# A change to a kernel

A Trainium2 kernel in raw Bass. Each change is traced through the code before it is run; then its result is given, and at the end why.

## The inputs

From the reference program:

~~~python
kernel_name = 'mk_flamingo_gated_d1_seqx_r4_c4e83a'
~~~

The reference program's inputs, by name, type and shape:

~~~text
x: float32 [8, 512, 256]
ctx_1024: float32 [8, 512, 256]
g_xattn: float32 [1]
g_ffn: float32 [1]
L0_xattn_Wq: float32 [256, 256]
L0_xattn_Wk: float32 [256, 256]
L0_xattn_Wv: float32 [256, 256]
L0_xattn_Wo: float32 [256, 256]
L0_ffn_Wg: float32 [256, 8]
L0_ffn_bg: float32 [8]
L0_ffn_W1: float32 [8, 256, 256]
L0_ffn_b1: float32 [8, 256]
L0_ffn_W2: float32 [8, 256, 256]
L0_ffn_b2: float32 [8, 256]
~~~

## The kernel

This version passes the check below. Parts that the changes do not touch are left out, as marked.

~~~python
from contextlib import ExitStack
import concourse.bass as bass
from concourse import mybir
ALU = mybir.AluOpType
ACT = mybir.ActivationFunctionType
AX = mybir.AxisListType
F32 = mybir.dt.float32
BF16 = mybir.dt.bfloat16
I32 = mybir.dt.int32
U32 = mybir.dt.uint32
P = 128
D = 256
KC = D // P
H = 16
EPS = 1e-5
T8 = 8
E = 8
DE = D + E
RING = 8
OUT = 8
EARLY = 2 * RING
SPREAD = 16 * T8
WARM = 7
LATE = 16 * (E // 2) * 3
W1 = KC * D + KC
W1_RING = 4
CAPPED = "an expert in the table is a count of at most E entries, capped at E - 1 where the table is made"
AHEAD = 3
YL_ORDER = (0, 2, 1)
TAB_TURNS = (EARLY // W1_RING - 2, 6)
MEAN, RSTD, TOK = D + E, D + E + 1, D + E + 2
ROW = D + E + 4
C_ID, C_TRI, C_REV, C_BASE, C_TRI8 = 0, P, 2 * P, 2 * P + 8, 2 * P + 16
C_TOK = C_TRI8 + 64
C_NUM = C_TOK + 32
C_BLK = C_NUM + E * 32
C_END = C_BLK + 2
def wait(eng, sem, value):
    if isinstance(value, int) and value <= 0:
        return
    eng.wait_ge(sem, value)
def wait_apart(eng, sem, value, passed):
    if isinstance(value, int) and value <= 0:
        return
    eng.wait_ge(sem, value)
    eng.sem_inc(passed, 1)
class Steps:
    def __init__(self, eng, sem, call, per_call):
        self.eng, self.sem, self.base, self.per, self.at = eng, sem, call * per_call, per_call, 0
    def then(self, ins, passed=None):
        ins.then_inc(self.sem, 1)
        self.at += 1
        assert self.at <= self.per
        if passed is None:
            self.eng.wait_ge(self.sem, self.base + self.at)
        else:
            wait_apart(self.eng, self.sem, self.base + self.at, passed)
def flamingo_block(nc, x, x_t, ctx_t, g_x, g_f, w_kv, w_qg, w_o, wo_t, bg, w1b, w2, b2, consts, out):
    tokens = x.shape[0]
    tiles = tokens // P
    pairs = tiles // 2
    region = P + tokens
    blocks = tiles + E - 1
    last_pair = pairs - 1
    last_batch = pairs // 2 - 1
    early_tiles = 2 * (last_pair - 3)
    assert EARLY * P <= early_tiles * P - E * (P - 1)
    x_v = x.rearrange("(p j) d -> p j d", p=P)
    rows = nc.dram_tensor("routed_rows", (E * region, ROW), F32).ap()
    with ExitStack() as stack:
        def sb(name, shape, dt=F32):
            return stack.enter_context(nc.sbuf_tensor("sb_" + name, shape, dt))
        def ps(name, shape):
            return stack.enter_context(nc.psum_tensor("ps_" + name, shape, F32))
        def sem(name):
            return stack.enter_context(nc.semaphore(name))
        cst = sb("cst", [P, C_END])
        wkv = sb("wkv", [P, 2, KC, D])
        wqg = sb("wqg", [P, KC, DE])
        wqg_c = sb("wqg_c", [P, KC, DE])
        wog = sb("wog", [P, KC, DE])
        mean_w = sb("mean_w", [P, P])
        bg_sb = sb("bg", [P, E])
        w2_sb = sb("w2", [P, E, KC, D])
        wo_sb = w2_sb[:, 0]
        b2_sb = sb("b2", [P, E, D])
        gates = sb("gates", [P, 2])
        tg = sb("tg", [P, 2])
        gelu_0 = sb("gelu_0", [P, 2])
        tri = sb("tri", [P, P], BF16)
        ones = sb("ones", [P, P], BF16)
        neg_half = sb("neg_half", [P, 2])
        x_sb = sb("x", [P, tiles, DE])
        ct = [sb(f"ct_{i}", [P, KC, 2, P]) for i in range(2)]
        xt = [sb(f"xt_{i}", [P, KC, 2, P]) for i in range(2)]
        st = sb("st", [P, 2, 6])
        mv = sb("mv", [P, 2, 2])
        ve = sb("ve", [P, 2])
        rstd = sb("rstd", [P, 2])
        q_n = sb("q_n", [P, 2, D])
        y_q = sb("y_q", [P, 16, 3, H])
        y_k = [sb(f"y_k_{i}", [P, 32 * H]) for i in range(2)]
        y_v = [sb(f"y_v_{i}", [P, 32 * H]) for i in range(2)]
        kb = [sb(f"kb_{i}", [P, T8, 32 * H]) for i in range(2)]
        vb = [sb(f"vb_{i}", [P, T8, 32 * H]) for i in range(2)]
        mx = sb("mx", [P, 32])
        pe_x = sb("pe_x", [P, 512])
        sm = sb("sm", [P, 32])
        rs = sb("rs", [P, 32])
        rt = sb("rt", [P, 32])
        at = sb("at", [P, 16, 3, H])
# ... lines 112 to 149 left out
        spare = wkv[:].rearrange("p v k c -> p (v k c)")
        xb = [sb(f"xb_{i}", [P, ROW])[:] for i in range(RING - 3)] + [spare[:, ROW * i:ROW * (i + 1)] for i in range(3)]
        xbn = [ct[0][:, i].rearrange("p s t -> p (s t)") for i in range(2)]
        xbt = [ct[1][:, i] for i in range(2)]
# ... lines 154 to 161 left out
        to = ps("to", [P, 512])
# ... lines 163 to 166 left out
        y_ps = [av[:, 0:D], to[:, 0:D]]
        y_last = [(y_ps[(blocks - 1) % 2][:, 0:P], 0, P), (h_ps[blocks % 2][:, 0:P], P, D)]
        lap_ps = qo[:, 960:992]
        def rows_of(j):
            return xs[j // 2][:, 2 * (j % 2):2 * (j % 2) + 2, :]
        def row_numbers(m):
            first = 4 if isinstance(m, int) and m == last_batch else 0
            return pos_i[:, first:first + 4]
        def rank_ps(m, first, end):
            bank = av if isinstance(m, int) and m == last_batch - 1 else qo[:, 448:512]
            return bank[:, first:end]
        cst_in, gate_in, late_in = sem("cst_in"), sem("gate_in"), sem("late_in")
# ... lines 179 to 203 left out
        pos_step, rank_read, pos_done = sem("pos_step"), sem("rank_read"), sem("pos_done")
        routed = sem("routed")
        pad_in = sem("pad_in")
        tab_step, tab_done, turned = sem("tab_step"), sem("tab_done"), sem("turned")
        left_done, taken_step, lap_step = sem("left_done"), sem("taken_step"), sem("lap_step")
        lap_done, lap_spread = sem("lap_done"), sem("lap_spread")
        xb_in = [sem(f"xb_in{i}") for i in range(RING)]
        w1_done = sem("w1_done")
        xbn_done, xbt_done, xbt_out = sem("xbn_done"), sem("xbt_done"), sem("xbt_out")
        h_done, gelu_done = sem("h_done"), sem("gelu_done")
        y_done, yb_done, yf_done, yl_done = sem("y_done"), sem("yb_done"), sem("yf_done"), sem("yl_done")
        stored = [sem(f"stored{i}") for i in range(OUT)]
        ident = cst[:, C_ID:C_ID + P]
        block = stack.enter_context(nc.Block(no_gpsimd_drain=True))
# ... lines 218 to 228 left out
        def has(k, shift):
            return not isinstance(k, int) or 0 <= k + shift < pairs
        def block_slots(eng, slot, skew, first=EARLY):
            with eng.Fori(first // RING, blocks // RING) as turn:
                for q in range(RING):
                    slot(RING * turn + q, q, turn)
            for b in range(blocks - blocks % RING, blocks + skew):
                slot(b, b % RING, b // RING)
        def divide(eng, n):
            eng.wait_ge(om_done, n + 1)
            eng.wait_ge(rt_done, n + 1)
            wait(eng, ot_done, n)
            eng.tensor_tensor(cn[:].rearrange("p u h i -> p h u i"), om[:].rearrange("p h (u i) -> p h u i", u=2),
                              rt[:].rearrange("p (u i) -> p u i", u=2).unsqueeze(1).broadcast_to([P, H, 2, H]),
                              ALU.mult).then_inc(cn_done, 1)
        def landed(sems, q, t, ahead, count):
            return sems[(q + ahead) % 2], count * (t + (q + ahead) // 2 + 1)
        def load_x(eng, n, i, count):
            wait(eng, x_in[i], count)
            eng.dma_start(x_sb[:, bass.ds(2 * n, 2), 0:D], x_v[:, bass.ds(2 * n, 2), :]).then_inc(x_in[i], 16)
        def load_ct(eng, n, i):
            wait(eng, kv_done, n - 1 if not isinstance(n, int) or n > 1 else 0)
            eng.dma_start(ct[i][:].rearrange("p a b c -> p (a b c)"),
                          ctx_t[bass.ds(n, 1)].rearrange("a p f -> p (a f)")).then_inc(ct_in[i], 16)
        def load_xt(eng, n, i):
            wait(eng, q_done, n - 1 if not isinstance(n, int) or n > 1 else 0)
            eng.dma_start(xt[i][:].rearrange("p a b c -> p (a b c)"),
                          x_t[bass.ds(n, 1)].rearrange("a p f -> p (a f)")).then_inc(xt_in[i], 16)
        def spread_k(eng, n, i, blocks_of):
            eng.wait_ge(yk_out, n + 1)
            for t in blocks_of:
                eng.dma_start(kb[i][H * t:H * t + H, t, :], y_k[i][H * t:H * t + H, :]).then_inc(kb_in[i], 16)
        def spread_v(eng, n, i, blocks_of):
            wait(eng, av_done, n - 1 if not isinstance(n, int) or n > 1 else 0)
            eng.wait_ge(yv_out, n + 1)
            for t in blocks_of:
# ... lines 265 to 267 left out
        def _(sp):
            def late_w2(e):
                sp.dma_start(w2_sb[:, bass.ds(e, 2)], w2[:, bass.ds(e, 2)]).then_inc(late_in, 16)
            def late_w1(e):
                sp.dma_start(w1_all[:, bass.ds(e, 2), :], w1b.rearrange("e p f -> p e f")[:, bass.ds(e, 2)]).then_inc(late_in, 16)
            def late_b2(e):
                sp.dma_start(b2_sb[:, bass.ds(e, 2), :].rearrange("p e d -> p (e d)"),
                             b2.rearrange("(e d) -> e d", d=D)[bass.ds(e, 2)].rearrange("e d -> (e d)").partition_broadcast(P)).then_inc(late_in, 16)
                sp.dma_start(rows.rearrange("(e r) w -> r e w", e=E)[0:P, bass.ds(e, 2)],
                             pad_row[:].unsqueeze(1).broadcast_to([P, 2, ROW])).then_inc(pad_in, 16)
# ... lines 278 to 292 left out
            def slot(k, q):
                spread_k(sp, k + 2, q, range(T8))
                spread_v(sp, k + 2, q, range(T8))
# ... lines 296 to 308 left out
            def fetch(b, q, turn):
                row = sp.value_load(tab[0:1, 0, bass.ds(b, 1)], min_val=0, max_val=(E - 1) * region + tokens)
                wait(sp, yf_done, b - RING + 1)
                sp.dma_start(xb[q], rows[bass.ds(row, P), :]).then_inc(xb_in[q], 16)
            sp.wait_ge(tab_done, TAB_TURNS[0])
            sp.wait_ge(routed, 32 * (last_pair - 3))
            for b in range(EARLY):
                fetch(b, b % RING, b // RING)
            sp.wait_ge(tab_done, sum(TAB_TURNS))
            sp.wait_ge(routed, 32 * pairs)
            sp.wait_ge(pad_in, 16 * E // 2)
            block_slots(sp, fetch, 0)
            for i in range(OUT):
                sp.wait_ge(stored[i], 16 * ((blocks + OUT - 1 - i) // OUT))
        @block.tensor
        def _(pe):
# ... lines 325 to 354 left out
            def project_q(n, i):
                wait(pe, qn_done, n)
                wait(pe, res_step, 3 * (n - 3) + 1 if not isinstance(n, int) or n > 2 else 0)
                project_264(xt[i], wqg_c, qo, q_done)
            def project_q_last():
                pe.wait_ge(xt_in[1], 16 * (pairs // 2))
                pe.wait_ge(yk_out, pairs)
                pe.wait_ge(yv_out, pairs)
                project_264(xt[1], wqg_c, pr, q_done)
# ... lines 364 to 391 left out
            def transpose_o(n):
                pe.wait_ge(cn_done, n + 1)
                wait(pe, ot_out, n)
                if isinstance(n, int) and n == 0:
                    pe.wait_ge(wog_ok, 1)
                for kc in range(KC):
# ... lines 398 to 402 left out
            def project_o(n):
                pe.wait_ge(ot_out, n + 1)
                pe.wait_ge(qn_done, n + 3)
                if isinstance(n, int) and n == 0:
                    pe.wait_ge(wog_ok, 1)
                project_264(ot, wog, qo, wo_done)
            def project_o_13(s):
                if s == 0:
                    pe.wait_ge(ot_out, last_pair - 1)
                    pe.wait_ge(res_step, 3 * (last_pair - 3) + 1)
                project_264(ot, wog, qo, wo_done, (s,))
# ... lines 414 to 423 left out
            def ranks(m):
                pe.wait_ge(oh_done, m + 1)
                if isinstance(m, int) and m == last_batch - 1:
                    pe.wait_ge(om_done, pairs)
                pe.matmul(rank_ps(m, 0, 5 * E), lhsT=tri[:], rhs=oh_b[:].rearrange("p s e -> p (s e)"), start=True, stop=False)
                for s in range(4):
                    last = pe.matmul(rank_ps(m, (s + 1) * E, 5 * E), lhsT=ones[:],
                                     rhs=oh_b[:, s].unsqueeze(1).broadcast_to([P, 4 - s, E]), start=False, stop=(s == 3))
                last.then_inc(rank_done, 1)
            def slot(k, q, t):
# ... lines 434 to 448 left out
                if has(k, -1):
                    project_o(k - 1)
                if q == 1 and has(k, -3):
                    ranks(t - 1)
                if isinstance(k, int) and k == 0:
                    wo_gates()
                pe.wait_ge(*landed(vb_in, q, t, 0, SPREAD))
# ... lines 456 to 463 left out
            def warm():
                pe.wait_ge(const_step, 1)
                for _ in range(WARM):
                    pe.matmul(av[:, 0:P], lhsT=mean_w[:], rhs=mean_w[:], start=True, stop=True)
            def pre():
                warm()
                project_first_k()
                pe.wait_ge(wq_in, 16)
                for kc in range(KC):
                    last = pe.matmul(qo[:, 0:DE], lhsT=mean_w[:], rhs=wqg[:, kc, :], start=(kc == 0), stop=(kc == KC - 1))
                last.then_inc(mean_done, 1)
                pe.wait_ge(wkv_in[1], 16)
                project_first_v(0)
                pe.wait_ge(wqg_ok, 1)
                pe.wait_ge(xt_in[0], 16)
                project_q(0, 0)
                project_first_v(1)
                pe.wait_ge(ct_in[1], 16)
                pe.wait_ge(yk_out, 1)
                project_kv(1, 1, 0)
                pe.wait_ge(yv_out, 1)
                project_kv(1, 1, 1)
                pe.wait_ge(cst_in, 16)
                pe.wait_ge(zero_ok, 1)
            def end():
                n = last_pair - 1
                pe.wait_ge(kb_in[0], SPREAD * (pairs // 2))
                scores(n, 0)
                project_q_last()
                transpose_o(n - 1)
                transpose_a(n)
                project_o_13(0)
                pe.wait_ge(vb_in[0], SPREAD * (pairs // 2))
                values(n, 0)
                pe.wait_ge(kb_in[1], SPREAD * (pairs // 2))
                scores(n + 1, 1)
                transpose_o(n)
                project_o_13(1)
                project_o_14(0)
                transpose_a(n + 1)
                project_o_14(1)
                pe.wait_ge(vb_in[1], SPREAD * (pairs // 2))
                values(n + 1, 1)
                pe.wait_ge(late_in, LATE)
                pe.wait_ge(tab_done, TAB_TURNS[0])
                transpose_b(0, 0)
                transpose_b(1, 1)
                layer1(0, 0, 0)
                transpose_o(n + 1)
                layer1(1, 1, 0)
                transpose_b(2, 0)
                project_o_15(0)
                ranks(last_batch - 1)
                project_o_15(1)
                layer2(0, 0)
                transpose_b(3, 1)
            def transpose_b(b, i):
                pe.wait_ge(xbn_done, b + 1)
                wait(pe, xbt_out, b - 1)
                if isinstance(b, int) and b == 0:
                    pe.wait_ge(res_step, 3 * (last_pair - 1) + 1)
                for kc in range(KC):
                    last = pe.transpose(x_t_ps[i][:, kc * P:(kc + 1) * P], xbn[i][:, kc * P:(kc + 1) * P], ident)
                last.then_inc(xbt_done, 1)
            def layer1(b, q, turn):
                i = q % 2
                pe.wait_ge(xbt_out, b + 1)
                pe.wait_ge(w1_done, b + 1)
                wait(pe, gelu_done, b - 1)
                for ic in range(KC):
                    for kc in range(KC):
                        last = pe.matmul(h_ps[i][:, ic * P:(ic + 1) * P],
                                         lhsT=w1_sb[q % W1_RING][:, kc * D + ic * P:kc * D + (ic + 1) * P],
                                         rhs=xbt[i][:, kc, :], start=(kc == 0), stop=(kc == KC - 1))
                last.then_inc(h_done, 1)
            def layer2(b, i):
                ex = pe.value_load(tab[0:1, 1, bass.ds(b, 1)], min_val=0, max_val=E - 1)
                pe.wait_ge(gelu_done, b + 1)
                if isinstance(b, int) and b > blocks - AHEAD + 1:
                    pe.wait_ge(yf_done, b - 1)
                else:
                    wait(pe, yb_done, b - 1)
                if isinstance(b, int) and b == 0:
                    pe.wait_ge(rank_read, 2 * last_batch)
                if isinstance(b, int) and b == 1:
                    pe.wait_ge(ot_out, pairs)
                parts = y_last if isinstance(b, int) and b == blocks - 1 else [(y_ps[i], 0, D)]
                for dst, first, end in parts:
                    for ic in range(KC):
                        last = pe.matmul(dst, lhsT=ht[i][:, ic, :],
                                         rhs=w2_sb[:, bass.ds(ex, 1), ic, first:end].rearrange("p a d -> p (a d)"),
                                         start=(ic == 0), stop=(ic == KC - 1))
                    last.then_inc(y_done, 1)
            def expert_slot(b, q, turn):
                i = q % 2
                known = isinstance(b, int)
                if not known or b < blocks:
                    layer1(b, q, turn)
                if not known or b > 0:
                    layer2(b - 1, 1 - i)
                if not known or b + 2 < blocks:
                    transpose_b(b + 2, i)
            slots(pe, pre, slot, end)
            for b in range(2, EARLY):
                if b == 5:
                    layer1(5, 5, 0)
                    layer2(4, 0)
                    pe.wait_ge(res_step, 3 * last_pair + 1)
                    ranks(last_batch)
                    transpose_b(7, 1)
                else:
                    expert_slot(b, b % RING, b // RING)
                if b == RING + 6:
                    pe.wait_ge(lap_done, 1)
                    pe.matmul(lap_ps, lhsT=ones[:], rhs=lap_d[:], start=True, stop=True).then_inc(lap_spread, 1)
            block_slots(pe, expert_slot, 1)
        @block.scalar
        def _(act):
            def scale_q(n, src=qo):
                act.wait_ge(q_done, n + 1)
                act.wait_ge(ln_pow, n + 1)
                wait(act, yq_out, n)
                act.copy(x_sb[:, bass.ds(2 * n, 2), D:DE], src[:].rearrange("p (s c) -> p s c", s=2)[:, :, D:DE])
                for s in range(2):
                    last = act.activation(q_n[:, s, :], src[:, 512 * s:512 * s + D], ACT.Copy, scale=rstd[:, s:s + 1])
                last.then_inc(qn_done, 1)
            def exps(n):
                act.wait_ge(sub_done, n + 1)
                act.activation(pe_x[:], pe_x[:], ACT.Exp, scale=float(H) ** -0.5).then_inc(exp_done, 1)
            def copy_at(n):
                act.wait_ge(at_done, n + 1)
                wait(act, av_done, n)
                act.copy(at[:, :, 0:3:2, :], tr[:].rearrange("p (a u i) -> p a u i", a=16, u=2)).then_inc(at_out, 1)
            def copy_ot(n, dst=ot):
                act.wait_ge(ot_done, n + 1)
                if dst is ot:
                    wait(act, wo_done, n if not isinstance(n, int) or n < last_pair else n - 1)
                act.copy(dst[:].rearrange("p k s (c t) -> p k (s c) t", c=4),
                         to[:].rearrange("p (k t b) -> p k b t", k=KC, b=T8)).then_inc(ot_out, 1)
            def slot(k, q, t):
                if has(k, 3):
                    load_ct(act, k + 3, 1 - q)
                if has(k, 2):
                    load_x(act, k + 2, q, 16 * (t + 1))
                    load_xt(act, k + 2, q)
                exps(k)
                if has(k, -1):
                    copy_ot(k - 1)
                if has(k, 1):
                    scale_q(k + 1)
                copy_at(k)
            def pre():
                act.dma_start(wkv[:, 0, 0, :], w_kv[0][:, 0, :]).then_inc(first_in, 16)
                act.dma_start(wkv[:, 0, 1, :], w_kv[0][:, 1, :]).then_inc(wkv_in[0], 16)
                act.dma_start(wkv[:, 1], w_kv[1]).then_inc(wkv_in[1], 16)
                load_x(act, 0, 0, 0)
                act.wait_ge(const_step, 1)
                act.activation(gelu_0[:], mean_w[:, 0:2], ACT.Exp)
                load_x(act, 1, 1, 0)
                act.dma_start(wo_sb, w_o).then_inc(wo_in, 16)
                act.dma_start(wog[:, :, 0:D], wo_t).then_inc(wo_in, 16)
                act.dma_start(gates[:, 0:1], g_x.partition_broadcast(P)).then_inc(gate_in, 16)
                act.dma_start(gates[:, 1:2], g_f.partition_broadcast(P)).then_inc(gate_in, 16)
                act.dma_start(bg_sb[:], bg.partition_broadcast(P)).then_inc(gate_in, 16)
                act.wait_ge(zero_ok, 1)
                act.wait_ge(kb_clear[0], 1)
                spread_k(act, 0, 0, range(4))
                scale_q(0)
                load_ct(act, 2, 0)
                act.wait_ge(vb_clear[0], 1)
                spread_v(act, 0, 0, range(1, T8, 2))
                act.wait_ge(gate_in, 48)
                act.activation(tg[:], gates[:], ACT.Tanh).then_inc(tanh_ok, 1)
            def expert_slot(b, q, turn):
                i = q % 2
                known = isinstance(b, int)
                if not known or b < blocks:
                    gelu(b, q)
                if not known or b + 2 < blocks:
                    copy_xbt(b + 2, i)
                if not known and q == 1:
                    act.wait_ge(tab_done, turn + 1)
                if not known or b + 3 < blocks:
                    copy_w1(b + 3, q + 3)
            def copy_w1(b, q):
                ex = act.value_load(tab[0:1, 1, bass.ds(b, 1)], min_val=0, max_val=E - 1)
                wait(act, gelu_done, b - W1_RING + 1)
                act.copy(w1_sb[q % W1_RING], w1_all[:, bass.ds(ex, 1), :].rearrange("p a f -> p (a f)")).then_inc(w1_done, 1)
            def gelu(b, q):
                i = q % 2
                act.wait_ge(h_done, b + 1)
                wait(act, y_done, b - 1)
# ... lines 656 to 659 left out
            def copy_xbt(b, i):
                act.wait_ge(xbt_done, b + 1)
                wait(act, h_done, b - 1)
                act.copy(xbt[i][:].rearrange("p a b -> p (a b)"), x_t_ps[i]).then_inc(xbt_out, 1)
            def end():
                n = last_pair - 1
                exps(n)
                copy_ot(n - 1)
                copy_at(n)
                scale_q(n + 1, pr)
                spread_v(act, n + 1, 1, range(1, T8, 2))
                copy_ot(n, ot_14)
                exps(n + 1)
                copy_at(n + 1)
                act.activation(gelu_0[:], tg[:], ACT.Gelu)
                act.wait_ge(tab_done, TAB_TURNS[0])
                act.wait_ge(late_in, LATE)
                copy_w1(0, 0)
                copy_xbt(0, 0)
                copy_xbt(1, 1)
                copy_w1(1, 1)
                gelu(0, 0)
                copy_ot(n + 1)
                copy_xbt(2, 0)
                copy_w1(2, 2)
            slots(act, pre, slot, end, last=4)
            copy_w1(3, 3)
            for b in range(1, W1_RING):
                expert_slot(b, b, 0)
            loop = blocks // W1_RING - 1
            with act.Fori(0, loop) as turn:
                for q in range(W1_RING):
                    expert_slot(W1_RING * turn + (W1_RING + q), q, turn)
            for b in range(W1_RING * (loop + 1), blocks):
                expert_slot(b, b % W1_RING, 0)
        @block.vector
        def _(dve):
# ... lines 697 to 708 left out
            def turn_k(n, i):
                dve.wait_ge(kv_done, n + 1)
                dve.transpose(y_k[i][:].rearrange("p (t j) -> p j t", j=H),
                              pr[:].rearrange("p (s v h j) -> p v j s h", s=2, v=2, h=H)[:, 0]).then_inc(yk_out, 1)
            def turn_v(n, i):
                dve.transpose(y_v[i][:].rearrange("p (t h) -> p h t", h=H),
                              pr[:].rearrange("p (s v h j) -> p v h s j", s=2, v=2, h=H)[:, 1]).then_inc(yv_out, 1)
# ... lines 716 to 728 left out
            def scores_of():
                return so[:].rearrange("p (t j) -> p t j", j=H)
            def largest(n):
                dve.wait_ge(score_done, n + 1)
                dve.tensor_reduce(mx[:], scores_of(), AX.X, ALU.max).then_inc(max_done, 1)
# ... lines 734 to 738 left out
            def sums(n):
                dve.wait_ge(exp_done, n + 1)
                dve.tensor_reduce(sm[:], pe_x[:].rearrange("p (t j) -> p t j", j=H), AX.X, ALU.add).then_inc(sum_done, 1)
# ... lines 742 to 746 left out
            def turn_inverse(n):
                dve.wait_ge(inv_done, n + 1)
                wait(dve, cn_done, n)
                dve.transpose(rt[:], rs[:]).then_inc(rt_done, 1)
            def turn_o(n):
                wait(dve, cn_done, n)
                dve.wait_ge(av_done, n + 1)
                dve.transpose(om[:], av[:].rearrange("p (t h) -> p h t", h=H)).then_inc(om_done, 1)
            def residual(n, j, src=qo):
                if isinstance(n, int) and n == last_pair - 1:
                    dve.wait_ge(routed, 32 * (n - 2))
                else:
                    wait(dve, routed, 32 * (n - 3) if not isinstance(n, int) or n > 3 else 0)
                if isinstance(n, int) and n == 0:
                    dve.wait_ge(tanh_ok, 1)
                dve.wait_ge(wo_done, n + 1)
                dve.scalar_tensor_tensor(rows_of(j)[:, :, 0:DE], src[:].rearrange("p (s c) -> p s c", s=2)[:, :, 0:DE],
                                         tg[:, 0:1], x_sb[:, bass.ds(2 * n, 2), :], ALU.mult, ALU.add).then_inc(res_step, 1)
            def stats_1(n, j):
                dve.wait_ge(res_step, 3 * n + 1)
                for s in range(2):
                    last = dve.bn_stats(st1[:, s, :], rows_of(j)[:, s, 0:D])
                last.then_inc(res_step, 1)
            def stats_2(n, j):
                wait_apart(dve, res_step, 3 * n + 2, passed_dve)
                for s in range(2):
                    last = dve.bn_aggr(rows_of(j)[:, s, MEAN:RSTD + 1], st1[:, s, :])
                last.then_inc(res_step, 1)
            def wide(ap):
                return ap.unsqueeze(1).broadcast_to([P, 4, E])
            def deep(ap):
                return ap.unsqueeze(2).broadcast_to([P, 4, E])
            def pick_1(m, xs):
                dve.wait_ge(res_pow, 2 * m + 2)
                dve.tensor_tensor(lg[:], xs[:, :, D:DE], deep(xs[:, :, RSTD]), ALU.mult).then_inc(pick_step, 1)
                dve.tensor_copy(xs[:, :, TOK], cst[:, bass.ds(C_TOK + 4 * m, 4)])
            def pick_2(m):
                dve.wait_ge(pick_step, 6 * m + 1)
                dve.tensor_tensor(lg[:], lg[:], wide(bg_sb[:]), ALU.add).then_inc(pick_step, 1)
            def pick_3(m):
                dve.wait_ge(pick_step, 6 * m + 2)
                dve.tensor_reduce(lm[:], lg[:], AX.X, ALU.max).then_inc(pick_step, 1)
            def pick_4(m):
                dve.wait_ge(pick_step, 6 * m + 3)
                dve.tensor_tensor(le[:], lg[:], deep(lm[:]), ALU.is_equal).then_inc(pick_step, 1)
            def pick_5(m):
                dve.wait_ge(pick_step, 6 * m + 4)
                dve.tensor_tensor(le[:], le[:], wide(cst[:, C_REV:C_REV + E]), ALU.mult).then_inc(pick_step, 1)
            def pick_6(m):
                dve.wait_ge(pick_step, 6 * m + 5)
                dve.tensor_reduce(lw[:], le[:], AX.X, ALU.max).then_inc(pick_step, 1)
            def pick_7(m):
                dve.wait_ge(pick_step, 6 * m + 6)
                wait(dve, rank_done, m)
                dve.tensor_tensor(oh_b[:, 0:4, :], le[:], deep(lw[:]), ALU.is_equal).then_inc(oh_done, 1)
            def read_ranks(m):
                dve.wait_ge(rank_done, m + 1)
                dve.tensor_tensor(rb[:], rank_ps(m, 0, 4 * E).rearrange("p (s e) -> p s e", s=4), wide(base[:]), ALU.add).then_inc(rank_read, 1)
            def place_1(m):
                dve.wait_ge(rank_read, 2 * m + 1)
                dve.tensor_tensor(base[:], rank_ps(m, 4 * E, 5 * E), base[:], ALU.add).then_inc(rank_read, 1)
                dve.tensor_tensor(rb[:], rb[:], oh_b[:, 0:4, :], ALU.mult).then_inc(pos_step, 1)
            def place_2(m):
                dve.wait_ge(pos_step, 2 * m + 1)
                dve.tensor_reduce(pos[:], rb[:], AX.X, ALU.add).then_inc(pos_step, 1)
            def place_3(m):
                dve.wait_ge(pos_step, 2 * m + 2)
                if not isinstance(m, int) or m < last_batch:
                    wait(dve, routed, 64 * m)
                dve.tensor_copy(row_numbers(m), pos[:]).then_inc(pos_done, 1)
            b_num, b_rows = cst[:, C_BLK:C_BLK + 1], cst[:, C_BLK + 1:C_BLK + 2]
            def tab_wait(which, step):
                dve.wait_ge(tab_step, 8 * which + step)
# ... lines 820 to 825 left out
            def tab_2(which):
                tab_wait(which, 1)
                dve.tensor_reduce(nb[:], nbm[:], AX.X, ALU.add).then_inc(tab_step, 1)
            def tab_2b():
                tab_wait(1, 2)
                dve.tensor_tensor(nb[:], nb[:], taken[:], ALU.subtract).then_inc(left_done, 1)
                dve.wait_ge(left_done, 1)
# ... lines 833 to 838 left out
            def tab_4(which):
                tab_wait(which, 3)
                dve.tensor_reduce(cum[:, 0, :], cmm[:], AX.X, ALU.add).then_inc(tab_step, 1)
# ... lines 842 to 852 left out
            def tab_7(which):
                tab_wait(which, 6)
                dve.tensor_scalar(tab_f[:, 1, 0:1], tab_f[:, 1, 0:1], float(E - 1), None, ALU.min)
                dve.tensor_tensor(at_row[:], at_row[:], mine[:], ALU.mult).then_inc(tab_step, 1)
            def tab_8(which):
                tab_wait(which, 7)
                dve.tensor_reduce(tab_f[:, 0, 0:1], at_row[:], AX.X, ALU.add).then_inc(tab_step, 1)
            def tab_9(which):
                tab_wait(which, 8)
                dve.transpose(tab_t[:].rearrange("p a b -> p (a b)"),
                              tab_f[:].rearrange("p a b -> p (a b)")).then_inc(turned, 1)
            def tab_10(which):
                dve.wait_ge(turned, which + 1)
                first, count = ((0, EARLY), (EARLY, 32))[which]
                dve.tensor_copy(tab[:, :, first:first + count], tab_t[:, :, 0:count]).then_inc(tab_done, TAB_TURNS[which])
            def taken_1():
                tab_wait(0, 5)
                dve.tensor_scalar(cum_e[:], cum[:], float(EARLY), None, ALU.min).then_inc(taken_step, 1)
            def taken_2():
                dve.wait_ge(taken_step, 1)
                dve.tensor_tensor(taken[:], cum_e[:, 0, :], cum_e[:, 1, :], ALU.subtract).then_inc(taken_step, 1)
            def taken_3():
                dve.wait_ge(taken_step, 2)
                dve.scalar_tensor_tensor(start[:], taken[:], float(P), cst[:, C_BASE:C_BASE + E],
                                         ALU.mult, ALU.add).then_inc(taken_step, 1)
            def lap_1():
                dve.wait_ge(tab_done, sum(TAB_TURNS))
                dve.scalar_tensor_tensor(past[:], slack[:], b_rows, mine[:], ALU.add, ALU.mult).then_inc(lap_step, 1)
            def lap_2():
                dve.wait_ge(lap_step, 1)
                dve.tensor_reduce(lap[:], past[:], AX.X, ALU.add).then_inc(lap_step, 1)
            def lap_3():
                dve.wait_ge(lap_step, 2)
                dve.tensor_scalar(lap_d[:], cst[:, C_ID:C_ID + 32], lap[:], None, ALU.mult).then_inc(lap_done, 1)
            def lap_4():
                dve.wait_ge(lap_spread, 1)
                dve.tensor_scalar(skip[:, EARLY:EARLY + 32], lap_ps, b_num, 2.0 * tokens, ALU.is_gt, ALU.mult).then_inc(lap_step, 1)
            def norm_b(b, q, turn):
                i = q % 2
# ... lines 892 to 895 left out
            def experts(b):
                _, four = nc.values_load_multi_w_load_instructions(tab[0:1, 1, bass.ds(b, 4)], engines=[mybir.EngineType.DVE],
                                                                   min_val=0, max_val=E - 1,
                                                                   skip_runtime_bounds_check_because=CAPPED)
                return four
            def finish(b, q, nth, ex):
                i, j = q % 2, q % OUT
                if ex is None:
                    ex = dve.value_load(tab[0:1, 1, bass.ds(b, 1)], min_val=0, max_val=E - 1)
                dve.wait_ge(y_done, b + 1)
                wait(dve, stored[j], 16 * nth)
                dve.tensor_tensor(yo[i][:], y_ps[i],
                                  b2_sb[:, bass.ds(ex, 1), :].rearrange("p a d -> p (a d)"), ALU.add).then_inc(yb_done, 1)
                dve.tensor_tensor(tok_i[j][:], xb[q][:, TOK:TOK + 1], skip[:, bass.ds(b, 1)], ALU.add)
                dve.wait_ge(yb_done, b + 1)
                dve.scalar_tensor_tensor(yf[j], yo[i][:], tg[:, 1:2], xb[q][:, 0:D], ALU.mult, ALU.add).then_inc(yf_done, 1)
            def yl(b):
                return y_q[:].rearrange("p a b h -> p (a b h)")[:, 0:D] if b == blocks - 1 else yo[b % 2][:]
            def prepare(b):
                j = b % OUT
                x_b = xb[b % RING]
                ex = dve.value_load(tab[0:1, 1, b:b + 1], min_val=0, max_val=E - 1)
                if b < blocks - 1:
                    dve.wait_ge(yf_done, b - 1)
                dve.wait_ge(stored[j], 16 * (b // OUT))
                dve.scalar_tensor_tensor(yl(b), b2_sb[:, bass.ds(ex, 1), :].rearrange("p a d -> p (a d)"), tg[:, 1:2],
                                         x_b[:, 0:D], ALU.mult, ALU.add).then_inc(yl_done, 1)
                dve.tensor_tensor(tok_i[j][:], x_b[:, TOK:TOK + 1], skip[:, b:b + 1], ALU.add)
            def finish_ahead(b):
                i, j = b % 2, b % OUT
                dve.wait_ge(yl_done, YL_ORDER.index(b - (blocks - AHEAD)) + 1)
                parts = y_last if b == blocks - 1 else [(y_ps[i], 0, D)]
                for nth, (src, first, end) in enumerate(parts):
                    dve.wait_ge(y_done, b + nth + 1)
                    last = dve.scalar_tensor_tensor(yf[j][:, first:end], src, tg[:, 1:2], yl(b)[:, first:end], ALU.mult, ALU.add)
                last.then_inc(yf_done, 1)
            def slot(k, c, t):
                batch = t - 1 if c % 2 == 1 and has(k, -3) else None
                q = c % 2
                j1, j2, rows_b = (c - 1) % 4, (c - 2) % 4, xs[(c - 3) % 4 // 2]
# ... lines 936 to 948 left out
                turn_inverse(k)
                if batch is not None:
                    pick_3(batch)
                    pick_4(batch)
                    pick_5(batch)
                    pick_6(batch)
                    pick_7(batch)
                if has(k, 1):
                    turn_q(k + 1)
                if has(k, 2):
                    stats_x_1(k + 2, q, t + 1)
                    wait_k(q, t)
                    turn_k(k + 2, q)
                if batch is not None:
                    read_ranks(batch)
                    place_1(batch)
                if has(k, 2):
                    stats_x_2(k + 2)
                if batch is not None:
                    place_2(batch)
                if has(k, 2):
                    wait_v(q, t)
                    turn_v(k + 2, q)
                if batch is not None:
                    place_3(batch)
                if isinstance(k, int) and k == 0:
                    setup_late()
                if has(k, -1):
                    residual(k - 1, j1)
            def end():
                n, m = last_pair - 1, last_batch - 1
                turn_o(n - 1)
                stats_1(n - 2, (n - 2) % 4)
                stats_2(n - 2, (n - 2) % 4)
                largest(n)
                shift(n)
                tab_1(0, m)
                sums(n)
                tab_2(0)
                invert(n)
                tab_3(0)
                turn_inverse(n)
                tab_4(0)
                tab_5(0)
                turn_q(n + 1)
                tab_6(0)
                tab_7(0)
                turn_o(n)
                divide(dve, n)
                tab_8(0)
                tab_9(0)
                tab_10(0)
                largest(n + 1)
                shift(n + 1)
                residual(n - 1, (n - 1) % 4)
                stats_1(n - 1, (n - 1) % 4)
                sums(n + 1)
                stats_2(n - 1, (n - 1) % 4)
                invert(n + 1)
                residual(n, n % 4, pr)
                norm_b(0, 0, 0)
                norm_b(1, 1, 0)
                turn_inverse(n + 1)
                stats_1(n, n % 4)
                turn_o(n + 1)
                divide(dve, n + 1)
                stats_2(n, n % 4)
                pick_1(m, xs[m % 2])
                norm_b(2, 2, 0)
                pick_2(m)
                taken_1()
                pick_3(m)
                taken_2()
                pick_4(m)
                taken_3()
                pick_5(m)
                pick_6(m)
                pick_7(m)
                norm_b(3, 3, 0)
                four[:] = experts(0)
                read_ranks(m)
                place_1(m)
                residual(n + 1, (n + 1) % 4)
                place_2(m)
                stats_1(n + 1, (n + 1) % 4)
                place_3(m)
                stats_2(n + 1, (n + 1) % 4)
            def wait_k(q, t):
                dve.wait_ge(*landed(kb_in, q, t, 0, SPREAD))
            def wait_v(q, t):
                dve.wait_ge(*landed(vb_in, q, t, 0, SPREAD))
            def pre():
                dve.memset(mean_w[:], 1.0 / D).then_inc(const_step, 1)
                dve.memset(neg_half[:], -0.5)
                dve.memset(ones[:], 1.0)
                dve.memset(y_q[:, :, 1, :], 0.0)
                dve.memset(at[:, :, 1, :], 0.0).then_inc(zero_ok, 1)
                dve.memset(kb[0][:].rearrange("p t f -> p (t f)"), 0.0).then_inc(kb_clear[0], 1)
                for i in range(2):
                    dve.memset(xs[i][:, :, TOK + 1], 0.0)
                dve.memset(oh_b[:, 4, :], 0.0)
                dve.memset(tab_f[:], 0.0)
                dve.memset(skip[:], 0.0)
                dve.memset(pad_row[:], 0.0).then_inc(const_step, 1)
                turn_first(0)
                dve.wait_ge(wq_in, 16)
                dve.wait_ge(mean_done, 1)
                dve.tensor_tensor(wqg_c[:], wqg[:], qo[:, 0:DE].unsqueeze(1).broadcast_to([P, KC, DE]),
                                  ALU.subtract).then_inc(wqg_ok, 1)
                stats_x_1(0, 0, 0)
                stats_x_2(0)
                turn_first(1)
                stats_x_1(1, 1, 0)
                stats_x_2(1)
                turn_q(0)
                turn_k(1, 1)
                turn_v(1, 1)
                dve.wait_ge(cst_in, 16)
                dve.tensor_copy(tri[:], cst[:, C_TRI:C_TRI + P])
                dve.wait_ge(const_step, 2)
                dve.tensor_copy(base[:], cst[:, C_BASE:C_BASE + E])
                dve.memset(pad_row[:, TOK:TOK + 1], 2.0 * tokens).then_inc(consts_ok, 1)
            def setup_late():
                dve.wait_ge(wo_in, 32)
                dve.wait_ge(wog_done, 1)
                dve.tensor_copy(wog[:, :, D:DE], to[:, 0:KC * E].rearrange("p (c e) -> p c e", c=KC)).then_inc(wog_ok, 1)
            four = []
            def ahead(b, q, turn):
                if not isinstance(b, int) or b + 3 < blocks:
                    norm_b(b + 3, (q + 3) % RING, turn + (q + 3) // RING)
            def behind(b, q, turn):
                known = isinstance(b, int)
                if q % 4 == 1 and (not known or 1 < b <= blocks - 3):
                    four[:] = experts(b - 1)
                ex = four[(q - 1) % 4] if four and (known or q > 0) else None
                if known and b > blocks - AHEAD:
                    finish_ahead(b - 1)
                elif not known or b > 0:
                    finish(b - 1, (q - 1) % RING, RING // OUT * turn + (q - 1) // OUT, ex)
                if known and blocks - AHEAD <= b < blocks - 1:
                    prepare(b)
                if known and b == blocks - AHEAD:
                    prepare(blocks - 1)
            def expert_slot(b, q, turn):
                ahead(b, q, turn)
                behind(b, q, turn)
            slots(dve, pre, slot, end, first=6, step=4)
            dve.wait_ge(late_in, LATE)
            m = last_batch
            expert_slot(1, 1, 0)
            ahead(2, 2, 0)
            pick_1(m, xs[m % 2])
            pick_2(m)
            pick_3(m)
            behind(2, 2, 0)
            ahead(3, 3, 0)
            pick_4(m)
            pick_5(m)
            pick_6(m)
            behind(3, 3, 0)
            ahead(4, 4, 0)
            pick_7(m)
            behind(4, 4, 0)
            ahead(5, 5, 0)
            read_ranks(m)
            place_1(m)
            place_2(m)
            place_3(m)
            behind(5, 5, 0)
            ahead(6, 6, 0)
            tab_1(1, m + 1)
            tab_2(1)
            behind(6, 6, 0)
            ahead(7, 7, 0)
            tab_2b()
            tab_3(1)
            tab_4(1)
            behind(7, 7, 0)
            ahead(8, 0, 1)
            tab_5(1)
            tab_6(1)
            behind(8, 0, 1)
            ahead(9, 1, 1)
            tab_7(1)
            tab_8(1)
            behind(9, 1, 1)
            ahead(10, 2, 1)
            tab_9(1)
            tab_10(1)
            behind(10, 2, 1)
            for b in range(RING + 3, EARLY):
                if b == RING + 4:
                    lap_1()
                    lap_2()
                    lap_3()
                if b == RING + 7:
                    lap_4()
                expert_slot(b, b % RING, b // RING)
            dve.wait_ge(lap_step, 3)
            block_slots(dve, expert_slot, 1)
        @block.gpsimd
        def _(pool):
            def pow_x(n):
                wait(pool, qn_done, n)
                wait_apart(pool, ln_step, 2 * n + 2, passed_pool)
                pool.tensor_scalar(ve[:], mv[:, :, 1], EPS, None, ALU.add).then_inc(ln_var, 1)
                pool.wait_ge(ln_var, n + 1)
                pool.tensor_tensor(rstd[:], ve[:], neg_half[:], ALU.pow).then_inc(ln_pow, 1)
            def pow_x1(n, j):
                wait(pool, res_pow, n)
                wait_apart(pool, res_step, 3 * n + 3, passed_pool)
                pool.tensor_scalar(ve1[:], rows_of(j)[:, :, RSTD], EPS, None, ALU.add).then_inc(res_var, 1)
                pool.wait_ge(res_var, n + 1)
                pool.tensor_tensor(rows_of(j)[:, :, RSTD], ve1[:], neg_half[:], ALU.pow).then_inc(res_pow, 1)
            def route_tile(j, s, batch):
                c = 2 * (j % 2) + s
                pool.indirect_dma_start(rows, bass.IndirectOffsetOnAxis(ap=row_numbers(batch)[:, c:c + 1], axis=0),
                                        rows_of(j)[:, s, :], None).then_inc(routed, 16)
            def route(j, batch):
                wait_apart(pool, pos_done, batch + 1, passed_pool)
                for s in range(2):
                    route_tile(j, s, batch)
            def route_nth(batch, i):
                if i == 0:
                    wait_apart(pool, pos_done, batch + 1, passed_pool)
                route_tile(2 * (batch % 2) + i // 2, i % 2, batch)
            def slot(k, c, t):
                if has(k, -1):
                    divide(pool, k - 1)
                if has(k, -2):
                    pow_x1(k - 2, (c - 2) % 4)
                if has(k, -4):
                    route(c, t - 2)
                if has(k, 2):
                    pow_x(k + 2)
            def end():
                n, m = last_pair - 1, last_batch - 1
                divide(pool, n - 1)
                for j in range(2):
                    route(2 * ((m - 1) % 2) + j, m - 1)
                pow_x1(n - 2, (n - 2) % 4)
                pow_x1(n - 1, (n - 1) % 4)
                pow_x1(n, n % 4)
                for i in range(2):
                    route_nth(m, i)
                pow_x1(n + 1, (n + 1) % 4)
                for i in range(2, 4):
                    route_nth(m, i)
            def pre():
                pool.memset(vb[0][:].rearrange("p t f -> p (t f)"), 0.0).then_inc(vb_clear[0], 1)
                pool.memset(kb[1][:].rearrange("p t f -> p (t f)"), 0.0).then_inc(kb_clear[1], 1)
                pool.wait_ge(zero_ok, 1)
                pow_x(0)
                pool.memset(vb[1][:].rearrange("p t f -> p (t f)"), 0.0).then_inc(vb_clear[1], 1)
                pow_x(1)
            limit = pool.to_reg(tokens - 1)
            def store(b, q, turn):
                j = q % OUT
                if isinstance(b, int) and b >= EARLY:
                    pool.wait_ge(yf_done, b + 1)
                else:
                    wait_apart(pool, yf_done, b + 1, passed_pool)
                pool.indirect_dma_start(out, bass.IndirectOffsetOnAxis(ap=tok_i[j][:, 0:1], axis=0),
                                        yf[j], None, bounds_check=limit, oob_is_err=False).then_inc(stored[j], 16)
            slots(pool, pre, slot, end, first=4, last=4, step=4)
            for b in range(EARLY):
                store(b, b % RING, b // RING)
                if b == 3:
                    for i in range(4):
                        route_nth(last_batch, i)
                        if i % 2 == 1:
                            pool.wait_ge(routed, 32 * pairs - 16 * (3 - i))
                elif b % 2 == 1:
                    pool.wait_ge(stored[(b - 1) % OUT], 16 * ((b - 1) // OUT + 1))
            block_slots(pool, store, 0)
def kernel(x, ctx_1024, g_xattn, g_ffn, L0_xattn_Wq, L0_xattn_Wk, L0_xattn_Wv, L0_xattn_Wo, L0_ffn_Wg,
           L0_ffn_bg, L0_ffn_W1, L0_ffn_b1, L0_ffn_W2, L0_ffn_b2):
    import concourse.bacc as bacc
    import numpy as np
    from concourse.bass_utils import run_bass_kernel_spmd
    a = {k: np.asarray(v) for k, v in locals().items() if k in (
        "x", "ctx_1024", "g_xattn", "g_ffn", "L0_xattn_Wq", "L0_xattn_Wk", "L0_xattn_Wv", "L0_xattn_Wo",
        "L0_ffn_Wg", "L0_ffn_bg", "L0_ffn_W1", "L0_ffn_b1", "L0_ffn_W2", "L0_ffn_b2")}
    shape = a["x"].shape
    tokens = shape[0] * shape[1]
    tiles = tokens // P
    pairs = tiles // 2
    region = P + tokens
    def chunked(w):
        return np.moveaxis(w.reshape(w.shape[:-2] + (KC, P, w.shape[-1])), -3, -2)
    ctx_t = a["ctx_1024"].reshape(P, pairs, 2, KC, P).transpose(1, 4, 3, 2, 0).reshape(pairs, P, KC * 2 * P)
    x_t = a["x"].reshape(P, pairs, 2, KC, P).transpose(1, 4, 3, 2, 0).reshape(pairs, P, KC * 2 * P)
    w_kv = np.stack([chunked(a["L0_xattn_Wk"].T), chunked(a["L0_xattn_Wv"].T)])
    w_qg = chunked(np.concatenate([a["L0_xattn_Wq"].T, a["L0_ffn_Wg"]], axis=1))
    w1 = chunked(a["L0_ffn_W1"]).reshape(E, P, KC * D)
    b1 = a["L0_ffn_b1"].reshape(E, KC, P).transpose(0, 2, 1)
    w1b = np.concatenate([w1, b1], axis=2)
    w2 = chunked(a["L0_ffn_W2"]).transpose(1, 0, 2, 3)
    p = np.arange(P)
    consts = np.zeros((P, C_END), np.float32)
    consts[:, C_ID:C_ID + P] = np.eye(P)
    consts[:, C_TRI:C_TRI + P] = p[:, None] < p[None, :]
    consts[:, C_REV:C_REV + E] = E - np.arange(E)
    consts[:, C_BASE:C_BASE + E] = region * np.arange(E) + P
    consts[:, C_TRI8:C_TRI8 + E * E] = (np.arange(E)[None, :] <= np.arange(E)[:, None]).reshape(-1)
    consts[:, C_TOK:C_TOK + tiles] = tiles * p[:, None] + np.arange(tiles)[None, :]
    consts[:, C_NUM:C_NUM + E * 32] = (region * np.arange(E)[:, None] + P + P * np.arange(32)[None, :]).reshape(-1)
    consts[:, C_BLK:C_BLK + 2] = np.stack([p, P * p], axis=1)
    ins = {
        "x_in": a["x"].reshape(tokens, D), "xt_in_": x_t, "ctx_in": ctx_t, "gx_in": a["g_xattn"], "gf_in": a["g_ffn"],
        "wkv_in": w_kv, "wqg_in": w_qg, "wo_in_": chunked(a["L0_xattn_Wo"]),
        "wot_in": chunked(a["L0_xattn_Wo"].T), "bg_in": a["L0_ffn_bg"], "w1_in_": w1b,
        "w2_in": w2, "b2_in": a["L0_ffn_b2"].reshape(-1), "consts_in": consts,
    }
    ins = {k: np.ascontiguousarray(v) for k, v in ins.items()}
    nc = bacc.Bacc("TRN2", target_bir_lowering=False, num_devices=1)
    aps = [nc.dram_tensor(k, v.shape, mybir.dt.from_np(v.dtype), kind="ExternalInput").ap() for k, v in ins.items()]
    out = nc.dram_tensor("out_rows", (tokens, D), F32, kind="ExternalOutput").ap()
    flamingo_block(nc, *aps, out)
    r = run_bass_kernel_spmd(nc, [ins], core_ids=[0])
    return r.results[0]["out_rows"].reshape(shape)
~~~

## The check

Each version is built for the chip and then run in the instruction-level simulator with its race detector on. The run must end, and the outputs must be finite and agree with the reference within bounds. A version can fail by a data race, a semaphore race, a deadlock, NaN or inf, wrong values, a read of memory that it has not written, or a refusal by the build. The simulator fills memory that was never written with NaN and refuses most reads of bytes that still belong to an earlier tile.

## Change 1, to the kernel above

~~~diff
--- before.py
+++ after.py
@@ -26,7 +26,7 @@
 W1_RING = 4
 CAPPED = "an expert in the table is a count of at most E entries, capped at E - 1 where the table is made"
 AHEAD = 3
-YL_ORDER = (0, 2, 1)
+YL_ORDER = (2, 0, 1)
 TAB_TURNS = (EARLY // W1_RING - 2, 6)
 MEAN, RSTD, TOK = D + E, D + E + 1, D + E + 2
 ROW = D + E + 4
@@ -567,9 +567,9 @@
             for b in range(2, EARLY):
                 if b == 5:
                     layer1(5, 5, 0)
-                    layer2(4, 0)
                     pe.wait_ge(res_step, 3 * last_pair + 1)
                     ranks(last_batch)
+                    layer2(4, 0)
                     transpose_b(7, 1)
                 else:
                     expert_slot(b, b % RING, b // RING)
@@ -1028,10 +1028,10 @@
                 four[:] = experts(0)
                 read_ranks(m)
                 place_1(m)
+                place_2(m)
+                place_3(m)
                 residual(n + 1, (n + 1) % 4)
-                place_2(m)
                 stats_1(n + 1, (n + 1) % 4)
-                place_3(m)
                 stats_2(n + 1, (n + 1) % 4)
             def wait_k(q, t):
                 dve.wait_ge(*landed(kb_in, q, t, 0, SPREAD))
@@ -1087,7 +1087,7 @@
                     finish(b - 1, (q - 1) % RING, RING // OUT * turn + (q - 1) // OUT, ex)
                 if known and blocks - AHEAD <= b < blocks - 1:
                     prepare(b)
-                if known and b == blocks - AHEAD:
+                if known and b == blocks - AHEAD - 1:
                     prepare(blocks - 1)
             def expert_slot(b, q, turn):
                 ahead(b, q, turn)
@@ -1106,8 +1106,8 @@
             pick_5(m)
             pick_6(m)
             behind(3, 3, 0)
+            pick_7(m)
             ahead(4, 4, 0)
-            pick_7(m)
             behind(4, 4, 0)
             ahead(5, 5, 0)
             read_ranks(m)
@@ -1184,16 +1184,18 @@
             def end():
                 n, m = last_pair - 1, last_batch - 1
                 divide(pool, n - 1)
-                for j in range(2):
-                    route(2 * ((m - 1) % 2) + j, m - 1)
+                route(2 * ((m - 1) % 2), m - 1)
                 pow_x1(n - 2, (n - 2) % 4)
+                route(2 * ((m - 1) % 2) + 1, m - 1)
                 pow_x1(n - 1, (n - 1) % 4)
                 pow_x1(n, n % 4)
-                for i in range(2):
-                    route_nth(m, i)
+                route_nth(m, 0)
                 pow_x1(n + 1, (n + 1) % 4)
-                for i in range(2, 4):
-                    route_nth(m, i)
+                route_nth(m, 1)
+                pool.wait_ge(routed, 64 * m + 16)
+                route_nth(m, 2)
+                route_nth(m, 3)
+                pool.wait_ge(routed, 64 * m + 48)
             def pre():
                 pool.memset(vb[0][:].rearrange("p t f -> p (t f)"), 0.0).then_inc(vb_clear[0], 1)
                 pool.memset(kb[1][:].rearrange("p t f -> p (t f)"), 0.0).then_inc(kb_clear[1], 1)
@@ -1214,13 +1216,15 @@
             for b in range(EARLY):
                 store(b, b % RING, b // RING)
                 if b == 3:
+                    pool.wait_ge(stored[2], 16)
                     for i in range(4):
                         route_nth(last_batch, i)
                         if i % 2 == 1:
                             pool.wait_ge(routed, 32 * pairs - 16 * (3 - i))
                 elif b % 2 == 1:
                     pool.wait_ge(stored[(b - 1) % OUT], 16 * ((b - 1) // OUT + 1))
-            block_slots(pool, store, 0)
+            for b in range(EARLY, blocks):
+                store(b, b % RING, b // RING)
 def kernel(x, ctx_1024, g_xattn, g_ffn, L0_xattn_Wq, L0_xattn_Wk, L0_xattn_Wv, L0_xattn_Wo, L0_ffn_Wg,
            L0_ffn_bg, L0_ffn_W1, L0_ffn_b1, L0_ffn_W2, L0_ffn_b2):
     import concourse.bacc as bacc
~~~

### Trace

1. Hunks, in order.
 - `YL_ORDER` becomes `(2, 0, 1)`; it sets the `yl_done` counts in `finish_ahead`.
 - PE at `b == 5`: `ranks(last_batch)` now precedes `layer2(4, 0)` (`qo`, `av`, `rank_done`, `y_done`).
 - DVE `end`: `place_2(m)` and `place_3(m)` move ahead of `residual(n + 1, ...)` (`pos`, `pos_i`, `pos_done`, `routed`).
 - `prepare(blocks - 1)` moves one slot earlier (`y_q`, `tok_i`, `xb`, `yl_done`).
 - `pick_7(m)` goes ahead of `ahead(4, 4, 0)` (`oh_b`, `oh_done`).
 - Pool `end`: the routes are interleaved with `pow_x1`, and two waits on `routed` are added.
 - Pool at `b == 3`: a wait on `stored[2]`; the loop over the later stores is unrolled.

2. Constants. `C_NUM = C_TOK + 32` and the 32 token columns fit tiles = 32, so pairs = 16, blocks = 39, last_pair = 15, last_batch = 7. Each tile routed adds 16 to `routed`, so a pair adds 32, a batch 64 and the total is 512, matching `32 * pairs`.

3. Does `YL_ORDER` fit the new order of `prepare`? At b = 35, `behind` runs `finish(34)` and then `prepare(38)`. At b = 36 come `finish(35)` and `prepare(36)`; at b = 37, `finish_ahead(36)` and `prepare(37)`. The increments come in the order 38, 36, 37. Indices 2, 0, 1 give waits of 1 for 38, 2 for 36 and 3 for 37. Each count is issued before its wait on the same engine. Closed.

4. Are `prepare(38)`'s operands ready at b = 35? The DVE loop covers turns 2 and 3 (b = 16 to 31), so 35 is a Python int. `ahead(35)` calls `norm_b(38, 6, 4)` first; its body is left out, so its wait on `xb_in` is not shown. It must consume that block from `xb[6]`. `tok_i[6]` was last read by store 30; `dve.wait_ge(stored[j], 16 * (b // OUT))` asks for 64, which is stores 6, 14, 22 and 30. The destination is `y_q`, not `yo`, so blocks 34 and 35 are not disturbed. `skip[:, 38:39]` follows `dve.wait_ge(lap_step, 3)`. `prepare(36)` still waits `yf_done >= 35` before it overwrites `yo[0]`. No fault here.

5. Can PE and DVE deadlock at `b == 5`? `ranks(7)` needs `oh_done >= 8`, from `pick_7(7)`, which now precedes `ahead(4)`. On DVE it comes after `behind(3)`, that is `finish(2)`, which needs `y_done >= 3` from `layer2(2)` at PE b = 3. `pick_1(7)` needs `res_pow >= 16`, from pool's `pow_x1(15)`. `behind(4)` needs `y_done >= 4`, from PE b = 4. `layer2(4)` is needed only by `finish(4)` in `behind(5)`, after `place_3(7)`. No cycle. `read_ranks(7)` reads `qo[:, 448:512]` while `layer2(4)` may write `y_ps[0]`, which is `av`: a different tensor. `pick_7` keeps its wait on `rank_done >= 7`, so `oh_b` is free.

6. Does `place_3(6)` in DVE `end` block? It waits `routed >= 64 * 6 = 384`. `residual(15)` already asked for `32 * (15 - 3) = 384`, so no new condition arises. Pool reaches 384 after pairs 10 and 11; pair 11 now follows `pow_x1(12)`, which needs `res_step >= 39` from `stats_2(12)`, at the head of DVE `end`. `residual(14)`, which wants 384 too, comes later than that on DVE. `place_2` retains `pos_step >= 13`. Closed.

7. Pool `end`, routing of batch 6 (m = 6). `route_nth(6, 0)` waits `pos_done >= 7`, whose producer `place_3(6)` waited for `routed >= 384`. Hence exactly 384 is on the semaphore before tile 24 is issued. `pow_x1(15)` needs `res_step >= 48`, from `stats_2(15)`, after `place_3(6)`: no deadlock. Then `route_nth(6, 1)` issues tile 25, so 416 has been issued.

8. Next is `pool.wait_ge(routed, 64 * m + 16)`, that is 400. Which increments may meet it? Tiles 24 and 25 have both been issued, and no wait on tile 24's completion lies between them: `pow_x1(15)` waits only on `res_pow`, `res_step` and `res_var`. So 16 increments out of a possible 32 meet it. The Trainium skill (DMA: Bandwidth & Descriptors) says that 16 engines finish independently and that two DMAs in flight sharing one semaphore can satisfy an earlier count with the later DMA's completions. The wait may therefore pass on tile 25's increments, or on a mixture.

9. Could queue order on pool close this? The same skill page says that nothing orders DMAs across the 16 engines and that sharing a queue is no substitute for the completion semaphore. The second wait, `64 * m + 48 = 432`, has the same form: after `route_nth(6, 2)` and `route_nth(6, 3)`, 448 has been issued, and 400 guarantees neither earlier tile.

10. Are the other `routed` waits of this partial form? `residual(13)` asks for 320, but `place_3(5)` on DVE already waited for 320 before pairs 10 and 11 could be issued. `residual(14)` is special-cased to 384 rather than 352, which is the complete count with pairs 10 and 11 in flight. At `b == 3` the waits are 480 after 30 tiles and 512 after 32, both complete. SP's 384 is ordered by `place_3(6)` ahead of tile 24. So each of those asks for everything that can have been issued; the two new waits alone stop 16 short.

11. Remaining places. `pool.wait_ge(stored[2], 16)` at `b == 3` waits on store 2 alone on its semaphore; store 10 needs DVE `finish(10)`, which waits `stored[2] >= 16`. It is exact. The unrolled stores 16 to 38 take the branch `pool.wait_ge(yf_done, b + 1)`; the former loop used `wait_apart` with the same count, so only `passed_pool` increments vanish, and no printed line waits on `passed_pool`. `finish` waits `stored[j]` before rewriting `yf[j]`.

12. Weighing. No data depends on the two new waits, so output values would be right: batch 6 is fully covered by SP's 512 before the late fetches. No deadlock or data race was found. What remains is a wait on `routed` at 400 and again at 432 that different DMA increments can meet. The forecast is a semaphore race at `pool.wait_ge(routed, 64 * m + 16)`, with some doubt over whether the detector treats one queue's increments as ordered.

Verdict before the run: it fails with a semaphore race (chance of passing: 23 in 100).

### Result

The version failed with a semaphore race.

~~~text
SemaphoreRace: Pool (I-5266) waits for semaphore $166 routed >= 400, which can be met by Pool (I-5254) (incremented it to 400) and also by Pool (I-5263) (incremented it to 416): on hardware the wait may pass after either.
~~~

## Trying a fix

Step 8 found this: I-5266 waits for 400, while I-5254 (tile 24, to 400) and I-5263 (tile 25, to 416) are both outstanding. Step 9 gives the same slip at 432. Repair needs complete counts, 416 and 448; raising the counts keeps the new interleaving and both waits.

~~~diff
--- before.py
+++ after.py
@@ -1193,8 +1193,8 @@
                 pow_x1(n + 1, (n + 1) % 4)
                 route_nth(m, 1)
-                pool.wait_ge(routed, 64 * m + 16)
+                pool.wait_ge(routed, 64 * m + 32)
                 route_nth(m, 2)
                 route_nth(m, 3)
-                pool.wait_ge(routed, 64 * m + 48)
+                pool.wait_ge(routed, 64 * m + 64)
             def pre():
                 pool.memset(vb[0][:].rearrange("p t f -> p (t f)"), 0.0).then_inc(vb_clear[0], 1)
~~~

Each wait now asks for every increment issued so far: 26 tiles give 416 and 28 give 448, and later tiles are issued only after the wait. Both counts are reachable without further DVE work, so no deadlock arises. The other printed waits on `routed` stay complete or ordered. A second fault may remain behind the first, most likely where left-out `norm_b` meets the earlier `prepare(blocks - 1)`, but none shows in printed lines. Chance of passing: 84 in 100.

The patched version passed the check.

The run confirms that complete counts of 416 and 448 clear the race, and that `norm_b` and the earlier `prepare(blocks - 1)`, the forecast's guess at left-out lines, hid no fault that the check finds; the version was not run on a chip. The patch cures the fault and keeps the whole change, but gives up the overlap of tile 25 with tile 26. No run tested either count alone, and no other printed wait needs mending. Complete counts are needed only if the two waits stay: by step 12 no data depends on them, so leaving both out would also remove the race.

## Why change 1 failed

The rule is in the message, and the Trainium skill (DMA: Bandwidth & Descriptors) supports it: a wait on a semaphore that several DMAs raise names one of them only if no other unfinished DMA can supply the count.

Before the change, pool's `end` had no wait on `routed` among the four tiles of batch 6. Its next one, at `b == 3`, asks for 480 with 30 tiles issued, a complete count, and SP takes 512 before its late fetches. On a chip the meaning of the partial counts would be just as ambiguous, but no printed access relies on them.

The trace in hindsight. The forecast before the run was right, by the right cause: steps 7 and 8 decided it, from a base of 384. One sentence of step 10 is false: "each of those asks for everything that can have been issued". `residual(13)` asks for 320 while pairs 10 and 11 may bring the count to 384, and SP asks for 384 while batch 6 may bring it to 448. What protects both is the step's other ground: `place_3(5)` and `place_3(6)` saw 320 and 384 complete before the later tiles could be issued. `residual(15)`, which now follows `place_3(6)`, is safe in the same way. In step 5, the sentence that `layer2(4)` is needed only by `finish(4)` is false too: `gelu(6)` on the scalar engine waits for `y_done` at 5, which `layer2(4)` supplies. The step's finding of no cycle holds, since neither `ranks(7)` nor `pick_7(7)` waits for `gelu(6)`. The result settles step 12's doubt: the detector does not treat one queue's increments as ordered. The second fault, at 432, was not run to a report; the patched version asks for 448 there. Step 4 left `norm_b` open, as its body is left out, and the patched version passed with it.

To carry over. When a wait is added on a semaphore shared by several DMAs, total the increments of every DMA that may have been issued by then. A wait below that total names no particular DMA unless the increments beyond its count are ordered after those that it counts, as when the later DMAs were issued only after another wait had seen that count complete.
